# A change to a kernel

A Trainium2 kernel in raw Bass. Each change is traced through the code before it is run; then its result is given, and at the end why.

## The inputs

The reference program's inputs, by name, type and shape:

~~~text
x: float32 [2, 256, 512]
ctx_4096: float32 [2, 512, 512]
L0_attn_norm_w: float32 [512]
L0_attn_in_proj_w: float32 [18560, 512]
L0_attn_conv_w: float32 [10240, 4]
L0_attn_conv_b: float32 [10240]
L0_attn_dt_bias: float32 [128]
L0_attn_A_log: float32 [128]
L0_attn_Dp: float32 [128]
L0_attn_gnorm_w: float32 [8192]
L0_attn_out_proj_w: float32 [512, 8192]
L0_xattn_Wq: float32 [512, 512]
L0_xattn_Wk: float32 [512, 128]
L0_xattn_Wv: float32 [512, 128]
L0_xattn_Wo: float32 [512, 512]
L0_ffn_gate_w: float32 [513, 3]
L0_ffn_gate_b: float32 [3]
L0_ffn_w1: float32 [3, 512, 512]
L0_ffn_b1: float32 [3, 512]
L0_ffn_w2: float32 [3, 512, 512]
L0_ffn_b2: float32 [3, 512]
~~~

## The kernel

This version passes the check below. Parts that the changes do not touch are left out, as marked.

~~~python
from contextlib import ExitStack
import concourse.bass as bass
from concourse import mybir
ALU = mybir.AluOpType
ACT = mybir.ActivationFunctionType
AX = mybir.AxisListType
F32 = mybir.dt.float32
BF16 = mybir.dt.bfloat16
F32R = mybir.dt.float32r
P = 128
NB, SEQ, D = 2, 256, 512
T = NB * SEQ
TT = T // P
KD = D // P
HEADS, HD, GROUPS, NST = 128, 64, 8, 128
DIN = HEADS * HD
TILES = DIN // P
U = TILES // GROUPS
HG = HEADS // GROUPS
KC = 4
GCH = DIN // GROUPS
EPS = 1e-5
EB = SEQ
CS = 512
CT = NB * CS
AH, KVH, AD = 32, 8, 16
REP = AH // KVH
KVW = KVH * AD
SCALE = AD ** -0.5
NE = 3
VIS = int(SEQ * 0.3)
SEL_B = 35
# ... lines 33 to 39 stand in the diff
        early = EarlyInputs(nc, ctx)
        ssm_block(nc, A, x_acc, early)
        attention_ffn_block(nc, A, x_acc, early)
class EarlyInputs:
    def __init__(self, nc, ctx):
        self.space = ctx.enter_context(nc.sbuf_tensor("early_space", [P, HG * T], F32))
        self.loaded = ctx.enter_context(nc.semaphore("early_loaded"))
        at = 0
        def place(width):
            nonlocal at
            part = self.space[:, at:at + KD * width].rearrange("p (k o) -> p k o", k=KD)
# ... lines 51 to 53 left out
def ssm_block(nc, A, x_acc, early):
    acs_pos = nc.dram_tensor("acs_pos", [3, HEADS, T], BF16).ap()
    acs_neg = nc.dram_tensor("acs_neg", [3, HEADS, T], BF16).ap()
    exp_acs = nc.dram_tensor("exp_acs", [HEADS, NB, P], F32).ap()
    with ExitStack() as ctx:
        def sb(name, shape, dt=F32):
            return ctx.enter_context(nc.sbuf_tensor(name, shape, dt))
        def sem(name):
            return ctx.enter_context(nc.semaphore(name))
# ... lines 63 to 65 left out
        tr_ps = bank("tr_ps")
        dif_ps = [bank("dif_ps0"), bank("dif_ps1")]
        y_ps = bank("y_ps")
        st_ps = bank("st_ps")
        off_ps = bank("off_ps")
        dif_ring = [dif_ps[0], dif_ps[1], y_ps, off_ps]
        out_ps = [dif_ps[0], dif_ps[1], tr_ps, st_ps]
        ident = sb("ident", [P, P])
        causal = sb("causal", [P, P])
        ones = sb("ones", [P, P])
        norm_w = sb("norm_w", [P, KD])
        conv_w = sb("conv_w", [P, TILES + 2 * GROUPS, KC])
        conv_b = sb("conv_b", [P, TILES + 2 * GROUPS])
        d_skip = sb("d_skip", [P, TILES])
        gnorm = sb("gnorm", [P, TILES])
        dt_bias = sb("dt_bias", [P, 1])
        a_log = sb("a_log", [P, 1])
# ... lines 83 to 89 stand in the diff
        w_hi = sb("w_hi", [P, WR, KD, P], F32R)
        w_lo = sb("w_lo", [P, WR, KD, P], F32R)
        wo_raw = sb("wo_raw", [P, 2, 2, D])
        wo_hi = sb("wo_hi", [P, U, D], F32R)
        wo_lo = sb("wo_lo", [P, U, D], F32R)
        dif_l = sb("dif_l", [P, HG // 4, T], BF16)
        dif_r = sb("dif_r", [P, HG // 4, T], BF16)
# ... lines 97 to 111 stand in the diff
        y_lo = sb("y_lo", [P, U, T], F32R)
        sq_sum = sb("sq_sum", [P, T])
        mean_sq = sb("mean_sq", [P, TT])
        rstd_g = sb("rstd_g", [P, TT])
        minus_half = sb("minus_half", [P, 8])
        ss = sb("ss", [P, TT])
        rs = sb("rs", [P, TT])
        lead = sb("lead", [P, 8])
        lead_act = sb("lead_act", [P, 2])
        bn6 = sb("bn6", [P, TT, 6])
        mv = sb("mv", [P, TT, 2])
        a_neg = sb("a_neg", [P, 1])
        a_exp = sb("a_exp", [P, 1])
        sq = bT
        x_norm = m_mat[:, 0:4, :]
        dt_u = m_mat[:, 4, :]
        dt_abs = m_mat[:, 5, :]
        dt_e = m_mat[:, 6, :]
        dt_den = m_mat[:, 7, :]
        dt_z = m_mat[:, 8, :]
        dt_z2 = m_mat[:, 9, :]
        dt_s = m_mat[:, 10, :]
        dtT = m_mat[:, 11, :]
        acs = m_mat[:, 12, :]
        rest = m_mat[:, 13, :]
        decT = m_mat[:, 14, 0:NB * P]
        eT = m_mat[:, 14, NB * P:2 * NB * P]
        aT = m_mat[:, 15, :]
        rest2 = y_tmp[:, 1, :]
        sq_junk = y_tmp[:, 0, :]
        w_dt = gate[:, 0, :].rearrange("p (k o) -> p k o", k=KD)
        hT = [conv_acc[:, 0, :], conv_acc[:, 1, :], hid[:, 0, :], hid[:, 1, :]]
        x_tok = wo_raw[:].rearrange("p a b d -> p (a b) d")
        all_parts = m_mat[:, 0:3, :].rearrange("p k t -> p (k t)").bitcast(BF16).rearrange(
            "p (k t) -> p k t", k=6)
        parts, nparts = all_parts[:, 0:3, :], all_parts[:, 3:6, :]
        h_split = sem("h_split"); h_low = sem("h_low"); s_const = sem("s_const"); s_chan = sem("s_chan"); s_x = sem("s_x"); s_wdt = sem("s_wdt")
        w_loaded = [sem(f"w_loaded{i}") for i in range(WR)]
        w_hi_done = sem("w_hi_done"); w_lo_done = sem("w_lo_done")
        dif_loaded = sem("dif_loaded")
        e_loaded = [sem(f"e_loaded{i}") for i in range(2)]; wo_loaded = [sem(f"wo_loaded{i}") for i in range(2)]
        scratch_out = sem("scratch_out");
        act_step = sem("act_step"); vec_step = sem("vec_step"); pool_step = sem("pool_step")
        pe_step = sem("pe_step")
        proj_ready = sem("proj_ready"); dif_ready = sem("dif_ready"); exp_done = sem("exp_done")
        tap_done = sem("tap_done"); conv_step = sem("conv_step"); conv_done = sem("conv_done")
# ... lines 158 to 164 stand in the diff
        rstd_ready = sem("rstd_ready"); out_ready = sem("out_ready"); out_added = sem("out_added")
        block = ctx.enter_context(nc.Block())
        HV = 2 * PAIRS
        def hid_half(u):
            return 2 + 2 * u
        def gate_half(u):
            return 3 + 2 * u
        @block.sync
        def _(sp):
            sp.dma_start(x_tok[:], A["x"]).then_inc(s_x, 16)
            for dst, src in ((ident, "ident"), (causal, "causal"), (norm_w, "norm_w"), (dt_bias, "dt_bias"),
                             (a_log, "a_log")):
                sp.dma_start(dst[:], A[src]).then_inc(s_const, 16)
# ... lines 178 to 181 left out
            def load_dif(g):
                for r in range(4):
                    for dst, src, row in ((dif_l, acs_neg, 3), (dif_r, acs_pos, 0)):
                        sp.dma_start(dst[32 * r + row:32 * r + row + 3],
                                     src[:, bass.ds(g * HG + r, HG // 4, 4), :]).then_inc(dif_loaded, 16)
            def load_e(g, q):
                for half in range(2):
                    src = exp_acs[bass.ds(g * HG + 4 * q + half, 2, 2)]
                    sp.dma_start(e_bc[half * HD:(half + 1) * HD, q % 2],
                                 src.unsqueeze(0).to_broadcast([HD, 2, NB, P])).then_inc(e_loaded[q % 2], 16)
            def load_wo(g, q):
                sp.dma_start(wo_raw[:, q % 2], A["w_out"][bass.ds(g * (U // 2) + q, 1)].rearrange(
# ... lines 194 to 200 stand in the diff
            load_wo(0, 0)
            load_wo(0, 1)
            sp.wait_ge(vec_step, V["parts"])
            sp.dma_start(acs_pos.rearrange("k h t -> h k t"), parts[:]).then_inc(scratch_out, 16)
            sp.dma_start(acs_neg.rearrange("k h t -> h k t"), nparts[:]).then_inc(scratch_out, 16)
            sp.wait_ge(act_step, S["eT"])
            sp.dma_start(exp_acs.rearrange("h b t -> h (b t)"), eT).then_inc(scratch_out, 16)
            sp.wait_ge(scratch_out, 48)
            sp.wait_ge(pool_step, 3)
            load_dif(0)
            load_e(0, 0)
# ... lines 212 to 221 left out
            def group(g, last):
                refill_w(g, 3)
                if not last:
                    sp.wait_ge(dif_ready, HG * g + HG)
# ... lines 226 to 246 left out
            sp.wait_ge(yd_ready, U * GROUPS)
            for name, dst in (("wk", early.wk), ("ctxT", early.ctxT), ("wv", early.wv), ("wq", early.wq)):
                sp.dma_start(dst, A[name]).then_inc(early.loaded, 16)
            sp.wait_ge(vec_step, V["ln"])
        @block.gpsimd
        def _(pool):
            nc.gpsimd.memset(dif_l[:], 1.0).then_inc(pool_step, 1)
            nc.gpsimd.memset(dif_r[:], 1.0).then_inc(pool_step, 1)
            nc.gpsimd.memset(minus_half[:], -0.5).then_inc(pool_step, 1)
            pool.wait_ge(pool_step, 3)
            pool.wait_ge(vec_step, V["ms"])
# ... lines 258 to 264 stand in the diff
                            dec_tok[:, :, bass.ds(g * HG + 2 * u + hh, 1)].to_broadcast([P, NB, HD]), ALU.mult)
                    ins.then_inc(hcd_done, 1)
                def gated_y(u):
                    pool.wait_ge(comb_done, U * g + u + 1 + 1)
                    late = y_tmp[:, u % 2, :].rearrange("p (b c t) -> p b c t", b=NB, c=2)[:, :, 1, :]
                    nc.gpsimd.tensor_tensor(late, late, off_tmp[:, u % 2], ALU.add).then_inc(y_added, 1)
                    pool.wait_ge(gate_done, U * g + u + 1 + 1)
                    pool.wait_ge(y_added, U * g + u + 1)
                    nc.gpsimd.tensor_tensor(y_tmp[:, u % 2, :], y_tmp[:, u % 2, :], gate[:, u % 2, :],
                                            ALU.mult).then_inc(gated, 1)
                def low_y(u):
# ... lines 276 to 282 left out
                    else:
                        nc.gpsimd.tensor_tensor(sq_sum[:].rearrange("p (c t) -> p c t", c=TT),
                                                sq[:].rearrange("p (c t) -> p c t", c=TT),
                                                ones[:].unsqueeze(1).to_broadcast([P, TT, P]), ALU.mult
# ... lines 287 to 302 left out
        def _(act):
# ... lines 304 to 308 left out
            act.wait_ge(s_const, 5 * 16)
            nc.scalar.activation(a_exp[:], a_log[:], ACT.Exp).then_inc(act_step, 1)
            act.wait_ge(pe_step, E["dt"])
            act.wait_ge(vec_step, V["u"])
            nc.scalar.activation(dt_abs, dt_u, ACT.Abs).then_inc(act_step, 1)
            act.wait_ge(act_step, 6)
            nc.scalar.activation(dt_e, dt_abs, ACT.Exp, scale=-1.0).then_inc(act_step, 1)
            act.wait_ge(vec_step, V["acs"])
            for b in range(NB):
                last = acs[:, b * EB + P - 1:b * EB + P]
                nc.scalar.activation(decT[:, b * P:(b + 1) * P], acs[:, b * EB:b * EB + P], ACT.Exp, bias=last,
# ... lines 320 to 326 stand in the diff
                act.wait_ge(vec_step, V["hT%d" % k])
                nc.scalar.copy(h_hi[:, k, :], hT[k]).then_inc(h_split, 1)
            def split_hi(g, n, ahead=0):
                j = n // 2
                act.wait_ge(w_loaded[j % WR], 16 * (PAIRS // WR * (g + ahead) + j // WR + 1))
                act.wait_ge(proj_ready, HV * (g + ahead) + n + 1)
                nc.scalar.copy(w_hi[:, n % WR].rearrange("p k o -> p (k o)"),
                               w_raw[:, j % WR, n % 2].rearrange("p k o -> p (k o)")).then_inc(w_hi_done, 1)
            act.wait_ge(vec_step, V["start"])
            for n in range(WR):
                split_hi(0, n)
            with act.Fori(0, GROUPS) as g:
                def tap(n, col, ps):
                    act.wait_ge(proj_ready, HV * g + (hid_half(n - 2) if n >= 2 else n) + 1 + WR)
                    act.wait_ge(hid_ready, (U + 2) * g + max(n - 1, 0) + 1)
                    nc.scalar.activation(conv_acc[:, n % 2, :], ps[:], ACT.Identity, bias=conv_b[:, col],
                                         scale=conv_w[:, col, KC - 1]).then_inc(tap_done, 1)
                def exps(h0, h1):
                    for h in range(h0, h1):
                        act.wait_ge(dif_ready, HG * g + h + 1)
                        nc.scalar.activation(m_mat[:, h, :], dif_ring[h % 4][:], ACT.Exp).then_inc(exp_done, 1)
                def silu(n, dst):
                    act.wait_ge(conv_done, (U + 2) * g + n + 1 + 1)
                    nc.scalar.activation(dst, conv_acc[:, n % 2, :], ACT.Silu).then_inc(hid_ready, 1)
                def hid_tile(u):
                    act.wait_ge(comb_done, U * g + max(u - 1, 0) + 1)
                    silu(2 + u, hid[:, u % 2, :])
                def silu_gate(u):
                    act.wait_ge(proj_ready, HV * g + gate_half(u) + 1 + WR)
                    if u >= 2:
                        act.wait_ge(gated, U * g + u - 1)
# ... lines 358 to 367 stand in the diff
                    nc.scalar.activation(wo_hi[:, u, :], wo_raw[:, u // 2 % 2, u % 2, :], ACT.Copy,
                                         scale=gnorm[:, bass.ds(g * U + u, 1)]).then_inc(wo_hi_done, 1)
                def high_y(u):
                    act.wait_ge(gated, U * g + u + 1)
# ... lines 372 to 384 stand in the diff
                tap(2, bass.ds(g * U, 1), proj_ps[0])
                split_hi(g, gate_half(1))
                hid_tile(0)
# ... lines 388 to 395 stand in the diff
                        split_hi(g, 0, 1)
                    tap(2 + u, bass.ds(g * U + u, 1), proj_ps[0])
                    if u < U - 1:
                        split_hi(g, gate_half(u + 1))
                    else:
                        split_hi(g, 1, 1)
                    hid_tile(u)
                    if u >= 2:
# ... lines 404 to 413 stand in the diff
            n = [0]
            def step(ins, name=None, wait=True):
                n[0] += 1
                ins.then_inc(vec_step, 1)
                if name:
                    assert V[name] == n[0], (name, n[0])
                if wait:
                    dve.wait_ge(vec_step, n[0])
            step(nc.vector.memset(ones[:], 1.0))
            dve.wait_ge(act_step, 4)
# ... lines 424 to 449 left out
            for c in range(TT):
                step(nc.vector.tensor_tensor_scan(acs[:, c * P:(c + 1) * P], ones[:], aT[:, c * P:(c + 1) * P],
# ... lines 452 to 457 left out
            step(nc.vector.tensor_scalar(nparts[:], parts[:], -1.0, None, ALU.mult), "parts")
            dve.wait_ge(pe_step, E["dt_tr"])
            step(nc.vector.tensor_copy(dt_tok[:], tr_ps[:].rearrange("p (c h) -> p c h", c=TT)))
            dve.wait_ge(pe_step, E["dec_tr"])
            step(nc.vector.tensor_copy(dec_tok[:], st_ps[:, 0:NB * P].rearrange("p (b h) -> p b h", b=NB)), "start")
            nc.vector.memset(rstd_g[:], 0.0).then_inc(out_added, TT)
            for k, s in enumerate((conv_done, comb_done, ms_done, y_lo_done)):
                nc.vector.memset(lead[:, k:k + 1], 0.0).then_inc(s, 1)
            nc.vector.memset(lead[:, 6:7], 0.0).then_inc(proj_ready, WR)
            nc.vector.memset(lead[:, 7:8], 0.0).then_inc(sq_done, 1)
            for k in range(KD):
                dve.wait_ge(h_split, k + 1)
                nc.vector.tensor_tensor(h_lo[:, k, :], hT[k], h_hi[:, k, :].bitcast(F32), ALU.subtract
                                        ).then_inc(h_low, 1)
            def split_lo(g, n, ahead=0):
                dve.wait_ge(w_hi_done, HV * (g + ahead) + n + 1)
                nc.vector.tensor_tensor(w_lo[:, n % WR].rearrange("p k o -> p (k o)"),
                                        w_raw[:, n // 2 % WR, n % 2].rearrange("p k o -> p (k o)"),
                                        w_hi[:, n % WR].rearrange("p k o -> p (k o)").bitcast(F32), ALU.subtract
# ... lines 477 to 483 stand in the diff
                    acc = conv_acc[:, n % 2, :].rearrange("p (b t) -> p b t", b=NB)
                    src = ps[:].rearrange("p (b t) -> p b t", b=NB)
                    for k in range(1, KC):
                        ins = nc.vector.scalar_tensor_tensor(
                            acc[:, :, k:], src[:, :, :SEQ - k], conv_w[:, col, KC - 1 - k], acc[:, :, k:],
                            ALU.mult, ALU.add)
                        if k < KC - 1:
                            ins.then_inc(conv_step, 1)
                            if between:
                                between[k - 1]()
                            dve.wait_ge(conv_step, (KC - 2) * ((U + 2) * g + n) + k)
# ... lines 495 to 501 stand in the diff
                        dt_tok[:, :, bass.ds(g * HG + 2 * u, 2)].unsqueeze(3).to_broadcast([P, TT, 2, HD]),
# ... lines 503 to 509 stand in the diff
                    dve.wait_ge(sq_done, U * g + max(u - 1, 0) + 1)
                    nc.vector.scalar_tensor_tensor(y_tmp[:, u % 2, :], hid[:, u % 2, :],
                                                   d_skip[:, bass.ds(g * U + u, 1)], y_ps[:], ALU.mult, ALU.add
                                                   ).then_inc(within_done, 1)
                def carried(u):
                    dve.wait_ge(e_loaded[u // 2 % 2], 32 * (2 * g + u // 4 + 1))
                    dve.wait_ge(off_ready, U * g + u + 1)
                    dve.wait_ge(within_done, U * g + u + 1)
                    nc.vector.tensor_tensor(off_tmp[:, u % 2], off_ps[:, 0:NB * P].rearrange("p (b t) -> p b t", b=NB),
                                            e_bc[:, u // 2 % 2, u % 2], ALU.mult).then_inc(comb_done, 1)
                def low_wo(u):
                    dve.wait_ge(wo_hi_done, U * g + u + 1)
                    nc.vector.scalar_tensor_tensor(wo_lo[:, u, :], wo_raw[:, u // 2 % 2, u % 2, :],
                                                   gnorm[:, bass.ds(g * U + u, 1)], wo_hi[:, u, :].bitcast(F32),
                                                   ALU.mult, ALU.subtract).then_inc(wo_lo_done, 1)
                conv(0, bass.ds(TILES + g, 1), proj_ps[0])
                split_lo(g, gate_half(0))
# ... lines 527 to 541 stand in the diff
                low_wo(0)
                for u in range(1, U):
                    to_tokens(u - 1)
                    if u < U - 1:
                        split_lo(g, hid_half(u + 1))
                    else:
                        split_lo(g, 0, 1)
                    conv(2 + u, bass.ds(g * U + u, 1), proj_ps[0],
                         (lambda: carried(u - 2) if u >= 2 else None, lambda: mix_head(2 * u)))
                    mix_head(2 * u + 1)
                    if u < U - 1:
                        split_lo(g, gate_half(u + 1))
# ... lines 554 to 558 left out
                carried(U - 2)
                split_lo(g, 2, 1)
                within(U - 1)
                carried(U - 1)
                dve.wait_ge(ss_ready, g + 1)
                nc.vector.tensor_scalar(mean_sq[:], off_ps[:, 0:TT], 1.0 / GCH, EPS, ALU.mult, ALU.add
                                        ).then_inc(ms_done, 1)
                dve.wait_ge(rstd_ready, g + 1)
                for t in range(TT):
                    dve.wait_ge(out_ready, TT * g + t + 1)
                    dve.wait_ge(out_added, TT * g + t + 1)
                    nc.vector.scalar_tensor_tensor(x_acc[:, t, :], out_ps[t][:], rstd_g[:, t:t + 1], x_acc[:, t, :],
                                                   ALU.mult, ALU.add).then_inc(out_added, 1)
            dve.wait_ge(out_added, TT * (GROUPS + 1))
# ... lines 573 to 582 left out
        def _(pe):
            pe.wait_ge(vec_step, V["xn"])
            pe.wait_ge(s_const, 5 * 16)
            for k in range(KD):
                if k >= 2:
                    pe.wait_ge(vec_step, V["hT%d" % (k - 2)])
                for t in range(TT):
                    ins = nc.tensor.transpose(proj_ps[k % 2][:, t * P:(t + 1) * P],
                                              x_norm[:, t, k * P:(k + 1) * P], ident[:])
# ... lines 592 to 594 left out
            for k in range(KD):
                ins = nc.tensor.matmul(proj_ps[0][:], w_dt[:, k, :], hT[k], start=k == 0, stop=k == KD - 1)
            ins.then_inc(pe_step, 1)
            pe.wait_ge(vec_step, V["dtT"])
            for c in range(TT):
                ins = nc.tensor.transpose(tr_ps[:, c * P:(c + 1) * P], dtT[:, c * P:(c + 1) * P], ident[:])
            ins.then_inc(pe_step, 1)
            pe.wait_ge(act_step, 9)
            for b in range(NB):
                ins = nc.tensor.transpose(st_ps[:, b * P:(b + 1) * P], decT[:, b * P:(b + 1) * P], ident[:])
# ... lines 605 to 611 stand in the diff
                    if 0 in ks:
                        pe.wait_ge(w_lo_done, HV * g + n + 1)
                        if n == 0:
                            pe.wait_ge(conv_done, (U + 2) * g + 1)
                        elif n == 1:
                            pe.wait_ge(gate_done, U * g + 1)
                        elif n == 3:
                            pe.wait_ge(conv_done, (U + 2) * g + 2 + 1)
                        elif n % 2:
                            pe.wait_ge(gate_done, U * g + (n - 3) // 2 + 1)
                        else:
                            u = (n - 2) // 2
                            pe.wait_ge(conv_done, (U + 2) * g + (u + 2 if u else 1) + 1)
                    for k in ks:
                        for i, (w, h) in enumerate(((w_hi, h_hi), (w_hi, h_lo), (w_lo, h_hi))):
                            ins = nc.tensor.matmul(ps[:], w[:, n % WR, k, :], h[:, k, :], start=k == 0 and i == 0,
# ... lines 628 to 668 stand in the diff
                        for hh in range(2):
                            rows = slice(hh * HD, (hh + 1) * HD)
                            ins = nc.tensor.matmul(y_ps[rows, cols], hc[:, u % 2, c, rows],
# ... lines 672 to 685 stand in the diff
                    for k in ks:
                        for i, (y, w) in enumerate(((y_hi, wo_hi), (y_hi, wo_lo), (y_lo, wo_hi))):
                            ins = nc.tensor.matmul(out_ps[t][:], y[:, k, t * P:(t + 1) * P], w[:, k, :],
                                                   start=k == 0 and i == 0, stop=k == U - 1 and i == 2)
                    if U - 1 in ks:
                        ins.then_inc(out_ready, 1)
                pe.wait_ge(dif_loaded, 128 * g + 128)
# ... lines 693 to 743 stand in the diff
                pe.wait_ge(comb_done, U * g + U + 1)
                for t in range(TT):
                    ins = nc.tensor.matmul(off_ps[:, t:t + 1], sq_sum[:, t * P:(t + 1) * P], ones[:, 0:1],
                                           start=True, stop=True)
                ins.then_inc(ss_ready, 1)
                pe.wait_ge(y_lo_done, U * g + U + 1)
                for t in range(TT):
                    out_proj(t, (7,))
def attention_ffn_block(nc, A, x_acc, early):
    k_parts_d = nc.dram_tensor("k_parts_d", [3, KVW, CT], BF16).ap()
# ... lines 754 to 756 left out
    with ExitStack() as ctx:
        def sb(name, shape, dt=F32):
            return ctx.enter_context(nc.sbuf_tensor(name, shape, dt))
        def sem(name):
            return ctx.enter_context(nc.semaphore(name))
# ... lines 762 to 767 left out
        ident = sb("ident2", [P, P])
# ... lines 769 to 781 left out
        ident_b = sb("ident_b2", [P, P], BF16)
# ... lines 783 to 844 left out
        def _(sp):
            sp.dma_start(ident[:], A["ident"]).then_inc(const_in, 16)
            sp.dma_start(ident_b[:], A["ident_b"]).then_inc(const_in, 16)
# ... lines 848 to 873 left out
            for name, dst in (("vision", vision), ("text", text), ("first", first), ("every", every),
                              ("b1", b1), ("gate_w", gate_w)):
                sp.dma_start(dst[:], A[name]).then_inc(small_in, 16)
# ... lines 877 to 923 left out
        def _(act):
            act.wait_ge(halves_set, 1)
            for b in range(NB):
                act.wait_ge(k_ready, b + 1)
                nc.scalar.copy(k_parts[:, 0, b * CS:(b + 1) * CS], banks[b]).then_inc(part1_done, 1)
            for b in range(NB):
                act.wait_ge(rest_done, b + 1)
                nc.scalar.copy(k_parts[:, 1, b * CS:(b + 1) * CS], rest[:, b, :]).then_inc(part2_done, 1)
            for j in range(KD + 1):
# ... lines 933 to 935 left out
                if j > 0:
                    act.wait_ge(rest_done, NB + j)
                    nc.scalar.copy(q_parts[:, 1, j - 1, :], rest[:, j - 1, :]).then_inc(part2_done, 1)
            def max_row(kv, s, h):
                act.wait_ge(mT_ready, REP * kv + h + 1)
                nc.scalar.copy(q_st[s][ROWS:ROWS + 3, h, :], odd_ps[ROWS:ROWS + 3, :]).then_inc(m_row_done, 1)
            def exps(kv, n):
                act.wait_ge(sc_ready, 8 * kv + n + 1)
                nc.scalar.activation(probs[:, n % 2, :], sc_ps[n % 2][:].rearrange("p a k -> p (a k)"), ACT.Exp
                                     ).then_inc(probs_done, 1)
            nc.scalar.copy(lead[:, 4:5], minus_half[:, 0:1]).then_inc(probs_done, 2)
            nc.scalar.copy(lead[:, 5:6], minus_half[:, 0:1]).then_inc(pv_done, 1)
            for h in (0, 1):
                max_row(0, 0, h)
            def head(kv, s, more=True):
                for n in range(2, 8):
                    exps(kv, n)
                    if n in (4, 5) and more:
                        max_row(kv + 1, (s + 1) % RING, n - 4)
                if more:
                    exps(kv + 1, 0)
                act.wait_ge(pv_ready, kv + 1)
                nc.scalar.copy(pv[:], pv_ps[:]).then_inc(pv_done, 1)
                if more:
                    exps(kv + 1, 1)
            exps(0, 0)
            exps(0, 1)
# ... lines 963 to 968 left out
            nc.scalar.activation(pe_[:], lg[:], ACT.Exp).then_inc(soft_out, 1)
# ... lines 970 to 976 left out
        def _(dve):
# ... lines 978 to 986 left out
            for b in range(NB):
                cols = slice(b * CS, (b + 1) * CS)
                dve.wait_ge(part2_done, b + 1)
                nc.vector.tensor_tensor(k_parts[:, 2, cols], rest[:, b, :], k_parts[:, 1, cols], ALU.subtract
# ... lines 991 to 1134 left out
        def _(pe):
# ... lines 1136 to 1148 left out
            def turn(src, ready, first_bank):
                for k in range(KD):
                    for t in range(TT):
                        ins = nc.tensor.transpose(banks[first_bank + k][:, t * P:(t + 1) * P],
                                                  src[:, t, k * P:(k + 1) * P], ident[:])
# ... lines 1154 to 1175 left out
            def max_row(kv, s, h, first=False):
# ... lines 1177 to 1182 left out
                for t in range(TT):
                    ins = nc.tensor.matmul(odd_ps[ROWS:ROWS + 3, t * P:(t + 1) * P], m_parts[:, s, t, h, :],
                                           ident_b[:], start=True, stop=True)
# ... lines 1186 to 1210 left out
            def turn_pv(kv):
# ... lines 1212 to 1214 left out
                for t in range(TT):
                    ins = nc.tensor.transpose(odd_ps[:, t * P:(t + 1) * P], pv[:, t * P:(t + 1) * P], ident[:])
# ... lines 1217 to 1317 left out
def kernel(**inputs):
    import numpy as np
    import concourse.bacc as bacc
    from concourse.bass_utils import run_bass_kernel_spmd
    w = {k: np.asarray(v) for k, v in inputs.items()}
    def columns(vec, n):
        return np.ascontiguousarray(vec.reshape(n, P).T)
# ... lines 1325 to 1328 left out
    parts = {}
# ... lines 1330 to 1332 left out
    main = np.stack([hid_w, gate_w], axis=2).reshape(GROUPS, U, P, 2, KD, P)
    bc = np.stack([b_w, c_w], axis=2)[:, None]
    pairs = np.concatenate([bc, main], axis=1).reshape(GROUPS * PAIRS, P, 2, KD, P)
    parts["w_main"] = np.concatenate([pairs, np.zeros((PAIRS,) + pairs.shape[1:], np.float32)])
    parts["w_dt"] = weight_tiles(wi[2 * DIN + 2 * GROUPS * NST:])[0]
    parts["w_out"] = w["L0_attn_out_proj_w"].T.reshape(GROUPS * U // 2, 2, P, D).transpose(0, 2, 1, 3)
    parts["x"] = w["x"].reshape(TT, P, D).transpose(1, 0, 2)
    nch = TILES + 2 * GROUPS
    parts["conv_w"] = w["L0_attn_conv_w"].reshape(nch, P, KC).transpose(1, 0, 2)
    parts["conv_b"] = columns(w["L0_attn_conv_b"], nch)
    parts["norm_w"] = columns(w["L0_attn_norm_w"], KD)
    parts["gnorm"] = columns(w["L0_attn_gnorm_w"], TILES)
    parts["d_skip"] = columns(np.repeat(w["L0_attn_Dp"], HD), TILES)
    parts["dt_bias"] = w["L0_attn_dt_bias"].reshape(HEADS, 1)
    parts["a_log"] = w["L0_attn_A_log"].reshape(HEADS, 1)
# ... lines 1348 to 1355 stand in the diff
    parts["ctxT"] = rows_k(w["ctx_4096"].reshape(CT, D).T)
    parts["wk"], parts["wv"] = rows_k(w["L0_xattn_Wk"]), rows_k(w["L0_xattn_Wv"])
    parts["wq"], parts["wo"] = rows_k(w["L0_xattn_Wq"]), rows_k(w["L0_xattn_Wo"])
    parts["w1"] = w["L0_ffn_w1"].reshape(NE, KD, P, D).transpose(2, 0, 1, 3)
    parts["w2"] = w["L0_ffn_w2"].reshape(NE, KD, P, D).transpose(2, 0, 1, 3)
    parts["b1"] = w["L0_ffn_b1"].reshape(NE, KD, P).transpose(2, 0, 1)
    parts["b2"] = w["L0_ffn_b2"]
    parts["gate_w"] = rows_k(w["L0_ffn_gate_w"][:D])
    parts["gate_r"] = w["L0_ffn_gate_w"][D]
    parts["gate_b"] = w["L0_ffn_gate_b"]
    token = np.arange(P).reshape(P, 1) * np.ones((1, P))
    parts["vision"] = (token < VIS).astype(np.float32)
    parts["text"] = (token >= VIS).astype(np.float32)
    parts["every"] = np.ones((P, P), np.float32)
    parts["first"] = (token == 0).astype(np.float32)
    nc = bacc.Bacc("TRN2", target_bir_lowering=False, num_devices=1)
    arrays, aps = {}, {}
    for name, a in parts.items():
        arrays["in_" + name] = np.ascontiguousarray(a)
# ... lines 1375 to 1378 left out
    got = np.asarray(r.results[0]["out_dram"]).reshape(P, TT, D)
    return np.ascontiguousarray(got.transpose(1, 0, 2).reshape(NB, SEQ, D))
~~~

## The check

Each version is built for the chip and then run in the instruction-level simulator with its race detector on. The run must end, and the outputs must be finite and agree with the reference within bounds. A version can fail by a data race, a semaphore race, a deadlock, NaN or inf, wrong values, a read of memory that it has not written, or a refusal by the build. The simulator fills memory that was never written with NaN and refuses most reads of bytes that still belong to an earlier tile.

## Change 1, to the kernel above

~~~diff
--- before.py
+++ after.py
@@ -33,7 +33,6 @@
 RING = 3
 PAIRS = U + 1
 WR = 3
-BIG = 1e38
 def decoder_program(nc, A):
     with ExitStack() as ctx:
         x_acc = ctx.enter_context(nc.sbuf_tensor("x_acc", [P, TT, D], F32))
@@ -83,7 +82,6 @@
         h_hi = sb("h_hi", [P, KD, T], F32R)
         h_lo = sb("h_lo", [P, KD, T], F32R)
         ident_b = sb("ident_b", [P, P], BF16)
-        above = sb("above", [P, TT, P], BF16)
         dt_tok = sb("dt_tok", [P, TT, HEADS])
         dec_tok = sb("dec_tok", [P, NB, HEADS])
         w_raw = sb("w_raw", [P, WR, 2, KD, P])
@@ -97,15 +95,14 @@
         e_bc = sb("e_bc", [P, 2, 2, NB, P])
         bT = sb("bT", [P, T])
         cT = sb("cT", [P, T])
-        b_tok = sb("b_tok", [P, NB, P])
         cb = sb("cb", [P, T])
+        cb_off = sb("cb_off", [P, NB, P])
         m_mat = early.space[:].rearrange("p (h t) -> p h t", h=HG)
         conv_acc = sb("conv_acc", [P, 2, T])
         hid = sb("hid", [P, 2, T])
         gate = sb("gate", [P, 2, T])
         hc = sb("hc", [P, 2, TT, P])
         hcd = sb("hcd", [P, 2, NB, P])
-        state = sb("state", [P, 2, NB, P])
         y_tmp = sb("y_tmp", [P, 2, T])
         off_tmp = sb("off_tmp", [P, 2, NB, P])
         y_hi = sb("y_hi", [P, U, T], F32R)
@@ -158,7 +155,6 @@
         hid_ready = sem("hid_ready"); gate_done = sem("gate_done")
         tr_ready = sem("tr_ready"); hc_done = sem("hc_done"); hcd_done = sem("hcd_done")
         cb_ready = sem("cb_ready"); cb_done = sem("cb_done"); m_done = sem("m_done")
-        st_ready = sem("st_ready"); st_copied = sem("st_copied")
         yd_ready = sem("yd_ready"); off_ready = sem("off_ready"); comb_done = sem("comb_done"); within_done = sem("within_done")
         y_added = sem("y_added"); y_hi_done = sem("y_hi_done"); y_lo_done = sem("y_lo_done"); gated = sem("gated"); sq_done = sem("sq_done")
         squared = sem("squared"); wo_hi_done = sem("wo_hi_done"); wo_lo_done = sem("wo_lo_done"); ss_ready = sem("ss_ready"); ms_done = sem("ms_done")
@@ -194,7 +190,7 @@
                     "a p u o -> (a p) u o")).then_inc(wo_loaded[q % 2], 16)
             for j in range(WR):
                 load_w(0, j)
-            for dst, src in ((ident_b, "ident_b"), (above, "above"), (conv_w, "conv_w"), (conv_b, "conv_b"), (d_skip, "d_skip"),
+            for dst, src in ((ident_b, "ident_b"), (conv_w, "conv_w"), (conv_b, "conv_b"), (d_skip, "d_skip"),
                              (gnorm, "gnorm")):
                 sp.dma_start(dst[:], A[src]).then_inc(s_chan, 16)
             sp.wait_ge(vec_step, V["x2"])
@@ -258,7 +254,7 @@
             nc.gpsimd.tensor_tensor(rs[:], ss[:], minus_half[:, 0:TT], ALU.pow).then_inc(pool_step, 1)
             with pool.Fori(0, GROUPS) as g:
                 def decay(u):
-                    pool.wait_ge(hc_done, (U + 1) * g + 2 + u)
+                    pool.wait_ge(hc_done, U * g + u + 1)
                     for hh in range(2):
                         ins = nc.gpsimd.tensor_tensor(
                             hcd[:, u % 2, :, hh * HD:(hh + 1) * HD], hc[:, u % 2, 0:TT:2, hh * HD:(hh + 1) * HD],
@@ -320,7 +316,7 @@
                                      scale=-1.0).then_inc(act_step, 1)
             nc.scalar.activation(eT.rearrange("p (b t) -> p b t", b=NB),
                                  acs.rearrange("p (b t) -> p b t", b=NB)[:, :, P:2 * P], ACT.Exp).then_inc(act_step, 1)
-            act.wait_ge(s_chan, 6 * 16)
+            act.wait_ge(s_chan, 5 * 16)
             for k, s in enumerate((hid_ready, gate_done)):
                 nc.scalar.copy(lead_act[:, k:k + 1], ones[:, 0:1]).then_inc(s, 1)
             for k in range(KD):
@@ -358,10 +354,6 @@
                     else:
                         act.wait_ge(y_lo_done, U * g + 1)
                     nc.scalar.activation(gate[:, u % 2, :], proj_ps[1][:], ACT.Silu).then_inc(gate_done, 1)
-                def state_copy(u):
-                    act.wait_ge(st_ready, U * g + u + 1)
-                    nc.scalar.copy(state[:, u % 2], st_ps[:, 0:NB * P].rearrange("p (b t) -> p b t", b=NB)
-                                   ).then_inc(st_copied, 1)
                 def scale_wo(u):
                     if u % 2 == 0:
                         act.wait_ge(wo_loaded[u // 2 % 2], 16 * (2 * g + u // 4 + 1))
@@ -372,13 +364,13 @@
                     nc.scalar.copy(y_hi[:, u, :], y_tmp[:, u % 2, :]).then_inc(y_hi_done, 1)
                     act.wait_ge(sq_done, U * g + u + 1)
                     nc.scalar.activation(sq[:], y_tmp[:, u % 2, :], ACT.Square).then_inc(squared, 1)
-                exps(0, 6)
+                exps(0, 4)
                 tap(0, bass.ds(TILES + g, 1), proj_ps[0])
                 split_hi(g, gate_half(0))
-                exps(6, 12)
+                exps(4, 8)
                 tap(1, bass.ds(TILES + GROUPS + g, 1), proj_ps[1])
                 split_hi(g, hid_half(1))
-                exps(12, 16)
+                exps(8, 16)
                 act.wait_ge(sq_done, U * g + 1)
                 silu(0, bT[:])
                 silu(1, cT[:])
@@ -388,8 +380,6 @@
                 silu_gate(0)
                 scale_wo(0)
                 for u in range(1, U):
-                    if u >= 2:
-                        state_copy(u - 2)
                     if u < U - 1:
                         split_hi(g, hid_half(u + 1))
                     else:
@@ -404,10 +394,8 @@
                         high_y(u - 2)
                     silu_gate(u)
                     scale_wo(u)
-                state_copy(U - 2)
                 split_hi(g, 2, 1)
                 high_y(U - 2)
-                state_copy(U - 1)
                 high_y(U - 1)
         @block.vector
         def _(dve):
@@ -477,7 +465,7 @@
                                         ).then_inc(w_lo_done, 1)
             for first in range(WR):
                 split_lo(0, first)
-            dve.wait_ge(s_chan, 6 * 16)
+            dve.wait_ge(s_chan, 5 * 16)
             with dve.Fori(0, GROUPS) as g:
                 def conv(n, col, ps, between=()):
                     dve.wait_ge(tap_done, (U + 2) * g + n + 1)
@@ -495,7 +483,7 @@
                         else:
                             ins.then_inc(conv_done, 1)
                 def to_tokens(u):
-                    dve.wait_ge(tr_ready, (U + 1) * g + 2 + u)
+                    dve.wait_ge(tr_ready, U * g + u + 1)
                     nc.vector.tensor_tensor(
                         hc[:, u % 2].rearrange("p c (h d) -> p c h d", h=2),
                         tr_ps[:].rearrange("p (c h d) -> p c h d", c=TT, h=2),
@@ -503,7 +491,8 @@
                         ALU.mult).then_inc(hc_done, 1)
                 def mix_head(h):
                     dve.wait_ge(exp_done, HG * g + h + 1)
-                    nc.vector.tensor_tensor(m_mat[:, h, :], m_mat[:, h, :], cb[:], ALU.mult).then_inc(m_done, 1)
+                    nc.vector.scalar_tensor_tensor(m_mat[:, h, :], m_mat[:, h, :], 1.0, cb[:], ALU.min, ALU.mult
+                                                   ).then_inc(m_done, 1)
                 def within(u):
                     dve.wait_ge(yd_ready, U * g + u + 1)
                     dve.wait_ge(y_lo_done, U * g + max(u - 1, 0) + 1)
@@ -527,15 +516,14 @@
                 conv(1, bass.ds(TILES + GROUPS + g, 1), proj_ps[1])
                 split_lo(g, hid_half(1))
                 conv(2, bass.ds(g * U, 1), proj_ps[0])
-                dve.wait_ge(tr_ready, (U + 1) * g + 1)
-                nc.vector.tensor_copy(b_tok[:], tr_ps[:, 0:NB * P].rearrange("p (b t) -> p b t", b=NB)
-                                      ).then_inc(hc_done, 1)
                 dve.wait_ge(cb_ready, g + 1)
                 nc.vector.tensor_tensor(cb[:].rearrange("p (c t) -> p c t", c=TT),
                                         y_ps[:].rearrange("p (c t) -> p c t", c=TT),
                                         causal[:].unsqueeze(1).to_broadcast([P, TT, P]), ALU.mult
                                         ).then_inc(cb_done, 1)
-                dve.wait_ge(cb_done, g + 1)
+                nc.vector.tensor_copy(cb_off[:], st_ps[:, 0:NB * P].rearrange("p (b t) -> p b t", b=NB)
+                                      ).then_inc(cb_done, 1)
+                dve.wait_ge(cb_done, 2 * g + 1)
                 split_lo(g, gate_half(1))
                 mix_head(0)
                 mix_head(1)
@@ -605,7 +593,7 @@
             ins.then_inc(pe_step, 1)
             pe.wait_ge(vec_step, V["start"])
             pe.wait_ge(h_low, KD)
-            pe.wait_ge(s_chan, 6 * 16)
+            pe.wait_ge(s_chan, 5 * 16)
             with pe.Fori(0, GROUPS) as g:
                 def project(n, ks=range(KD)):
                     ps = proj_ps[n % 2]
@@ -628,41 +616,32 @@
                                                    stop=k == KD - 1 and i == 2)
                     if KD - 1 in ks:
                         ins.then_inc(proj_ready, 1)
-                def difs(h0, h1):
-                    for h in range(h0, h1):
-                        if h >= 4:
-                            pe.wait_ge(exp_done, HG * g + h - 3)
-                        r, j = 32 * (h % 4), h // 4
-                        nc.tensor.matmul(dif_ring[h % 4][:], ident_b[:], above[:].rearrange("p c t -> p (c t)"),
-                                         start=True, stop=False)
-                        for c in range(TT):
-                            cols = slice(c * P, (c + 1) * P)
-                            ins = nc.tensor.matmul(dif_ring[h % 4][:, cols], dif_l[r:r + 6, j, cols],
-                                                   dif_r[r:r + 6, j, cols], start=False, stop=c == TT - 1)
-                        ins.then_inc(dif_ready, 1)
+                def difs(q):
+                    if q:
+                        pe.wait_ge(exp_done, HG * g + 4 * q)
+                    for c in range(TT):
+                        cols = slice(c * P, (c + 1) * P)
+                        for i in range(4):
+                            r = 32 * i
+                            ins = nc.tensor.matmul(dif_ring[i][:, cols], dif_l[r:r + 6, q, cols],
+                                                   dif_r[r:r + 6, q, cols], start=True, stop=True)
+                            if c == TT - 1:
+                                ins.then_inc(dif_ready, 1)
                 def transposes(u):
+                    if u == 0:
+                        pe.wait_ge(out_added, TT * g + 3)
                     pe.wait_ge(hid_ready, (U + 2) * g + 3 + u + 1)
-                    pe.wait_ge(hc_done, (U + 1) * g + 1 + u)
+                    pe.wait_ge(hc_done, U * g + u)
                     for c in range(TT):
                         cols = slice(c * P, (c + 1) * P)
                         ins = nc.tensor.transpose(tr_ps[:, cols], hid[:, u % 2, cols], ident[:])
                     ins.then_inc(tr_ready, 1)
-                def states(u):
-                    pe.wait_ge(hcd_done, U * g + u + 1)
-                    if u == 0:
-                        pe.wait_ge(out_added, TT * g + TT)
-                    else:
-                        pe.wait_ge(st_copied, U * g + u)
-                    for b in range(NB):
-                        ins = nc.tensor.matmul(st_ps[:, b * P:(b + 1) * P], b_tok[:, b, :], hcd[:, u % 2, b, :],
-                                               start=True, stop=True)
-                    ins.then_inc(st_ready, 1)
                 def within(u):
                     if u == 0:
-                        pe.wait_ge(cb_done, g + 1)
+                        pe.wait_ge(cb_done, 2 * g + 1)
                     else:
                         pe.wait_ge(within_done, U * g + u)
-                    pe.wait_ge(hc_done, (U + 1) * g + 2 + u)
+                    pe.wait_ge(hc_done, U * g + u + 1)
                     pe.wait_ge(m_done, HG * g + 2 * u + 2)
                     for c in range(TT):
                         cols = slice(c * P, (c + 1) * P)
@@ -672,14 +651,14 @@
                                                    m_mat[:, 2 * u + hh, cols], start=True, stop=True)
                     ins.then_inc(yd_ready, 1)
                 def carried(u):
-                    pe.wait_ge(st_copied, U * g + u + 1)
+                    pe.wait_ge(hcd_done, U * g + u + 1)
                     if u == 0:
+                        pe.wait_ge(cb_done, 2 * g + 2)
                         pe.wait_ge(ms_done, g + 1)
                     else:
                         pe.wait_ge(comb_done, U * g + u + 1)
                     for b in range(NB):
-                        late = slice(b * EB + P, (b + 1) * EB)
-                        ins = nc.tensor.matmul(off_ps[:, b * P:(b + 1) * P], state[:, u % 2, b, :], cT[:, late],
+                        ins = nc.tensor.matmul(off_ps[:, b * P:(b + 1) * P], hcd[:, u % 2, b, :], cb_off[:, b, :],
                                                start=True, stop=True)
                     ins.then_inc(off_ready, 1)
                 def out_proj(t, ks):
@@ -693,51 +672,46 @@
                 pe.wait_ge(comb_done, U * g + 1)
                 pe.wait_ge(ms_done, g + 1)
                 pe.wait_ge(out_added, TT * g + 2)
-                for n in range(2):
-                    difs(6 * n, 6 * n + 3)
-                    project(n, (0, 1))
-                    difs(6 * n + 3, 6 * n + 6)
-                    project(n, (2, 3))
-                difs(12, 16)
+                difs(0)
+                project(0)
+                difs(1)
+                project(1)
+                difs(2)
                 project(hid_half(0))
-                project(gate_half(0), (0, 1))
-                pe.wait_ge(hid_ready, (U + 2) * g + 1 + 1)
-                pe.wait_ge(out_added, TT * g + 3)
-                for b in range(NB):
-                    ins = nc.tensor.transpose(tr_ps[:, b * P:(b + 1) * P], bT[:, b * EB:b * EB + P], ident[:])
-                ins.then_inc(tr_ready, 1)
-                project(gate_half(0), (2, 3))
+                difs(3)
+                project(gate_half(0))
                 pe.wait_ge(hid_ready, (U + 2) * g + 2 + 1)
                 pe.wait_ge(exp_done, HG * g + HG)
+                pe.wait_ge(out_added, TT * g + TT)
                 for c in range(TT):
                     cols = slice(c * P, (c + 1) * P)
-                    ins = nc.tensor.matmul(y_ps[:, cols], bT[:, cols], cT[:, cols], start=True, stop=True)
+                    nc.tensor.matmul(y_ps[:, cols], bT[:, cols], cT[:, cols], start=True, stop=True)
+                for b in range(NB):
+                    early_s, late_t = slice(b * EB, b * EB + P), slice(b * EB + P, (b + 1) * EB)
+                    ins = nc.tensor.matmul(st_ps[:, b * P:(b + 1) * P], bT[:, early_s], cT[:, late_t],
+                                           start=True, stop=True)
                 ins.then_inc(cb_ready, 1)
                 for u in range(1, U):
                     project(hid_half(u), (0, 1))
                     transposes(u - 1)
                     project(hid_half(u), (2, 3))
-                    if u >= 2:
-                        carried(u - 2)
                     project(gate_half(u))
                     within(u - 1)
-                    states(u - 1)
+                    carried(u - 1)
                 pe.wait_ge(y_lo_done, U * g + 4 + 1)
                 out_proj(0, range(0, 4))
                 transposes(U - 1)
                 out_proj(1, range(0, 4))
-                carried(U - 2)
                 within(U - 1)
-                states(U - 1)
+                carried(U - 1)
                 pe.wait_ge(wo_lo_done, U * g + U)
                 pe.wait_ge(y_lo_done, U * g + U - 2 + 1)
                 out_proj(0, (4, 5))
                 out_proj(1, (4, 5))
-                carried(U - 1)
                 pe.wait_ge(y_lo_done, U * g + U - 1 + 1)
                 out_proj(0, (6,))
                 out_proj(1, (6,))
-                pe.wait_ge(hc_done, (U + 1) * g + U + 1)
+                pe.wait_ge(hc_done, U * g + U)
                 out_proj(2, range(7))
                 out_proj(3, range(7))
                 pe.wait_ge(sq_done, U * g + U + 1)
@@ -1348,8 +1322,6 @@
     parts["ident"] = np.eye(P, dtype=np.float32)
     import ml_dtypes
     parts["ident_b"] = np.eye(P).astype(ml_dtypes.bfloat16)
-    parts["above"] = np.ascontiguousarray(np.broadcast_to(
-        (np.tril(np.ones((P, P)), -1) * -BIG)[:, None], (P, TT, P))).astype(ml_dtypes.bfloat16)
     parts["causal"] = np.triu(np.ones((P, P), np.float32))
     def rows_k(m):
         return m.reshape(-1, P, m.shape[-1]).transpose(1, 0, 2)
~~~

### Trace

1. The hunks, in the diff's order.
 - `BIG` and `above` go, from SBUF, the DMA list and the host arrays. `s_chan` waits drop from 6*16 to 5*16 on ACT, DVE and PE.
 - `b_tok` (1 KiB per partition) and `state` (2 KiB) go; `cb_off` `[P, NB, P]` (1 KiB) comes in. SBUF use shrinks.
 - `st_ready` and `st_copied` go, with `state_copy` and `states`.
 - Pool `decay`, DVE `to_tokens`, PE `transposes`, `within` and the tail recount `hc_done`/`tr_ready` from U+1 to U per group.
 - ACT splits its exps 4/4/8 instead of 6/6/4.
 - `mix_head` becomes min(m, 1.0) * cb.
 - DVE copies `st_ps` to `cb_off`; `cb_done` now rises by two per group.
 - PE `difs(q)` does four heads over four banks, without the mask matmul. `carried` multiplies `hcd` by `cb_off`.

2. `s_chan`. The list is now ident_b, conv_w, conv_b, d_skip, gnorm: five DMAs, 80. The three printed waits ask for 80, the full total, so partial completions cannot meet them early.

3. Algebra of the carried part. Before: state[n,d] = sum_s B[s,n] hcd[s,d], then off[d,t] = sum_n state[n,d] C[n,t]. Now st_ps[s,t] = sum_n bT[n,s] cT[n,t], with s in the first half of each batch and t in the second; off[d,t] = sum_s hcd[s,d] cb_off[s,t]. This is the same product reassociated. Shapes are [128,128] per batch, and both operands are F32 in SBUF. `off_ps[:, b*P:(b+1)*P]` is unchanged.

4. Mask. Does an unmasked exponential spoil the sum? `causal` is `np.triu`, so cb is zero where s > t. There the difference is positive and exp may be large, but `ALU.min` with 1.0 comes before the multiply, so even +inf gives 1 * 0 = 0 rather than NaN. For s <= t the exponent is at most zero up to rounding, so min alters nothing of note. The written m_mat values end finite. Whether an intermediate +inf out of the ACT Exp occurs depends on A_log and dt: about 127 steps must sum past roughly 88. The inputs are not printed. The check as stated asks for finite outputs, so this remains a modest risk only.

5. `difs` by hand, g = 0. difs(0) writes dif_ps0, dif_ps1, y_ps and off_ps, after `out_added` >= 2, `comb_done` >= 1 and `ms_done` >= 1, all supplied by the leads. For later g those thresholds mean out_proj(0), out_proj(1), the last `carried` and mean_sq have been read; DVE `within(U-1)` precedes `carried(U-1)`, which covers y_ps. difs(1) waits exp_done 4, difs(2) 8, difs(3) 12. Each bank i is written only by row tile 32*i, so concurrent row tiles use different banks, which the Trainium skill requires of row tiles. Every matmul has start=True and stop=True on disjoint columns, so nothing accumulates. The increments fall on c = TT-1 in head order i = 0..3; the skill states that matmuls complete in program order, so `dif_ready` >= 4q+i+1 names the right head. Rows r:r+6 at 0, 32, 64, 96 are the same row starts as before.

6. Does 4/4/8 deadlock? PE: difs(0), project(0), difs(1), project(1), difs(2), project(2), difs(3), project(3). ACT: exps 0-3, tap(0) needing project(0), split_hi(3) needing proj_ready 4 = WR + project(0), exps 4-7 needing difs(1), tap(1) needing project(1), split_hi(4) needing 5, then exps 8-15. The last four need difs(3), behind project(2). project(2) waits w_lo_done 3 and conv_done 2; conv(0) runs on DVE after tap(0). project(3) waits conv(1) and split_lo(3), both fed by work ACT has already done. No cycle.

7. cb stage. PE waits hid_ready (U+2)g+3; with the lead of 1 that is silu(1), so bT and cT both exist. exp_done HG*g+HG frees y_ps. out_added TT*g+TT: the lead TT plus TT per group, so out_proj(3) of the previous group has been read from st_ps. DVE makes those increments before conv(0) of this group, so no cycle. One `cb_ready` sits on the last matmul; y_ps matmuls precede it and complete in order.
 DVE writes cb (2g+1), then cb_off (2g+2). DVE waits 2g+1 before `mix_head` reads cb. PE within(0) waits 2g+1 before it overwrites y_ps, carried(0) waits 2g+2 before it reads cb_off. Both increments come from one FIFO engine, so 2g+1 can be met only with the first present. In the next group, cb_off is rewritten after cb_ready, which follows the last `carried` read on PE.

8. bT doubles as `sq`. Could ACT square into bT before PE reads it? high_y(0) waits `gated`, which waits `comb_done`, then off_ready, and that follows the cb matmuls on PE. silu(0) of the next group waits sq_done U*g+1, the Pool's last use. cT is rewritten after conv_done, which depends on this group's projections, after the old cb reads. Closed.

9. Slot reuse once `state` is gone. hcd[u%2] is rewritten by decay(u) after hc_done U*g+u+1. That follows to_tokens(u), tr_ready of transposes(u), and on PE transposes(u) comes after carried(u-1). So carried(u-2) has read the slot; u = 2 and u = U-1 both hold, since carried(U-2) is the last loop trip. hc[u%2] is rewritten by to_tokens(u), and carried(u-1) waited hcd_done u, so decay(u-2) has finished reading. hid[u%2] is guarded by comb_done in `hid_tile`, which follows transposes(u-2).

10. Counts of hc_done at group g: transposes(0) waits U*g, everything earlier; within(0) waits U*g+1; the tail waits U*g+U before out_proj(2) writes tr_ps. The increments are only `to_tokens`, U per group if the omitted DVE lines keep to_tokens(U-1) (the tail needs it as before). transposes(0) also waits out_added TT*g+3 for tr_ps.

11. carried ordering. PE carried(u-1) in trip u waits comb_done U*g+u, with the lead that is DVE carried(u-2). DVE does it within conv(2+u) of trip u, which needs project(hid_half(u)), issued earlier on PE, and off_ready of trip u-1. Trip 1 waits ms_done and cb_done. Middle trip u = 4: comb of index 2, off_ready of index 2 came in trip 3. Tail: carried(U-1) waits comb of U-2, which DVE does after its loop, needing off_ready from trip U-1. No cycle. out_proj(0, 0..3) before transposes(U-1) needs y_lo index 3, available several trips back. out_proj(3) writes st_ps after carried(0) waited 2g+2, so the cb_off copy has finished.
 The omitted Pool and DVE lines are unchanged and place `decay` and `within` as states and within needed them.

12. Operand rules. scalar_tensor_tensor takes m_mat and cb in SBUF with an immediate. The cb_off copy has one PSUM input on VectorE. Both are within the skill's limits, and neither has two SBUF inputs in different quadrants.

13. Weighing. No printed line gives a race, a cycle or a changed value. The riskiest new access is the read of `cb_off` from a bank shared with out_proj(3), closed by `pe.wait_ge(cb_done, 2 * g + 2)` and by out_added TT*g+TT. What stays open is an inf in the masked triangle, neutralised by min before the multiply, and the omitted lines. The forecast is a pass.

Verdict before the run: it passes the check (chance of passing: 82 in 100).

### Result

The version produced NaN or inf.

~~~text
NonfiniteError: dt.float32@dif_ps0_set:[[512, 128], [1, 512]]_acted has 32512 nonfinite elements, 49.609375%
~~~

## Trying a fix

Step 4 left this open as a modest risk. The 32512 nonfinite elements of `dif_ps0` are 4 * 128 * 127 / 2, the strict triangle of all four chunks: Exp overflows there before `ALU.min` runs. A repair must bound the exponent before Exp; ACT can do that without restoring `above`.

~~~diff
--- before.py
+++ after.py
@@ -155,5 +155,5 @@
         hid_ready = sem("hid_ready"); gate_done = sem("gate_done")
         tr_ready = sem("tr_ready"); hc_done = sem("hc_done"); hcd_done = sem("hcd_done")
-        cb_ready = sem("cb_ready"); cb_done = sem("cb_done"); m_done = sem("m_done")
+        cb_ready = sem("cb_ready"); cb_done = sem("cb_done"); m_done = sem("m_done"); dif_clipped = sem("dif_clipped")
         yd_ready = sem("yd_ready"); off_ready = sem("off_ready"); comb_done = sem("comb_done"); within_done = sem("within_done")
         y_added = sem("y_added"); y_hi_done = sem("y_hi_done"); y_lo_done = sem("y_lo_done"); gated = sem("gated"); sq_done = sem("sq_done")
@@ -341,5 +341,9 @@
                     for h in range(h0, h1):
                         act.wait_ge(dif_ready, HG * g + h + 1)
-                        nc.scalar.activation(m_mat[:, h, :], dif_ring[h % 4][:], ACT.Exp).then_inc(exp_done, 1)
+                        nc.scalar.activation(m_mat[:, h, :], dif_ring[h % 4][:], ACT.Relu, scale=-1.0
+                                             ).then_inc(dif_clipped, 1)
+                        act.wait_ge(dif_clipped, HG * g + h + 1)
+                        nc.scalar.activation(m_mat[:, h, :], m_mat[:, h, :], ACT.Exp, scale=-1.0
+                                             ).then_inc(exp_done, 1)
                 def silu(n, dst):
                     act.wait_ge(conv_done, (U + 2) * g + n + 1 + 1)
~~~

Relu of the negated difference is zero in the masked triangle, so Exp gives 1 there and `causal` clears it; elsewhere the exponent is unchanged. `dif_clipped` rises HG per group and orders Exp after Relu. `exp_done` still follows the bank's only read. One semaphore comes in where the change removed two. The remaining risks are support for Relu and a later fault in the carried part, which the first run may never have reached. Chance of passing: 85 in 100.

The patched version passed the check.

The run confirms that bounding the exponent before `Exp` cures the fault, and that the regrouped `difs`, `cb_off` and `carried` run through to agreeing outputs; the patched version was not run on a chip. It adds one ACT instruction per head. `ALU.min` with 1.0 in `mix_head` now has nothing left to clip, so the plain product would do. PE still frees a bank on `exp_done`, although `dif_clipped` marks its only read.

## Why change 1 failed

The rule that decides is the check's own: it lists NaN or inf as a failure, and the message, which names the bank `dif_ps0` with `_acted`, shows that the result of an activation is tested at the activation itself, so a clamp on DVE afterwards is too late. Before the change, the matmul of `ident_b` and `above` put -`BIG` into the masked triangle ahead of `Exp`, which then gave zero there.

On a chip (not run), the code turns inf into 1.0 and multiplies by a zero of `causal`, so likely only the checker objects.

The trace in hindsight. Step 4 went wrong in its weighing. It named the overflow, then closed it with "The check as stated asks for finite outputs, so this remains a modest risk only." The check also lists NaN or inf among the failures without limiting them to outputs.

"about 127 steps must sum past roughly 88" was too mild: the full triangle includes adjacent tokens, so one step sufficed. The input values are not printed, but the removed mask of -1e38 ahead of `Exp`, and the `min` with 1.0 added after it, both showed that positive exponents were to be expected there, with nothing printed to bound them below 88.

Step 13 repeated the error as "neutralised by min before the multiply". Steps 9, 10 and 11, on slot reuse and the counts of `hc_done` and `comb_done`, decide the rest and hold; the patched version keeps that reorganisation.

To carry over. When a mask added before an `Exp` is replaced by a clamp after it, check whether the unmasked exponent can overflow at the activation itself, since this check rejects inf on the way even where a later min and a zero factor would remove it.
